# A change to a kernel

A Trainium2 kernel in raw Bass. Each change is traced through the code before it is run; then its result is given, and at the end why.

## The inputs

The reference program's inputs, by name, type and shape:

~~~text
x: float32 [6250, 512]
src: int32 [106250]
dst: int32 [106250]
L0_gnn_Wq: float32 [512, 512]
L0_gnn_Wk: float32 [512, 512]
L0_gnn_Wv: float32 [512, 512]
L0_gnn_Wo: float32 [512, 512]
L0_gnn_ln1_g: float32 [512]
L0_gnn_ln1_b: float32 [512]
L0_gnn_ln2_g: float32 [512]
L0_gnn_ln2_b: float32 [512]
L0_gnn_W1: float32 [512, 256]
L0_gnn_b1: float32 [256]
L0_gnn_W2: float32 [256, 512]
L0_gnn_b2: float32 [512]
~~~

## The kernel

This version passes the check below. Parts that the changes do not touch are left out, as marked.

~~~python
import concourse.bass as bass
from concourse import mybir
from contextlib import ExitStack
N, E, DM, H, DFF = 6250, 106250, 512, 8, 256
DK = DM // H
P = 128
GT = 8
NSLOT = 3
GROUPS = 105
TILES = GROUPS * GT
BLOCKS, BROWS = 7, 120
FULL_ROWS = E // P
TAIL = E % P
LAST_ROWS = FULL_ROWS - (BLOCKS - 1) * BROWS
NT = (N + P - 1) // P
LAST_START = N - P
W = DM + 2 * H
# ... lines 18 to 23 left out
FAR = 1.0e6
EPS = 1e-5
assert TILES * P >= E and GROUPS % NSLOT == 0 and BLOCKS * BROWS == TILES
# ... lines 27 to 33 left out
def build(nc, x, src, dst, Wq, Wk, Wv, Wo, ln1_g, ln1_b, ln2_g, ln2_b, W1, b1, W2, b2, out):
# ... lines 35 to 37 left out
    with ExitStack() as ctx:
        def sb(name, shape, dt=f32, scope=ctx):
            return scope.enter_context(nc.sbuf_tensor(name, shape, dt))
# ... lines 41 to 56 left out
        parts = dram("parts", [TILES * FEW + 1, W])
        more_parts = dram("more_parts", [TILES * MORE, W])
        firsts = dram("firsts", [TILES + 1, W])
        bank = [ctx.enter_context(nc.psum_tensor(f"bank{i}", [P, 512], f32)) for i in range(8)]
# ... lines 61 to 63 left out
        iota_row = sb("iota_row", [P, P])
        edge_nodes = sb("edge_nodes", [P, TILES, 2], i32)
        edge_runs = sb("edge_runs", [P, TILES, 2])
        run_nodes = sb("run_nodes", [P, GROUPS], i32)
# ... lines 68 to 74 left out
        with ExitStack() as st:
# ... lines 76 to 89 left out
            run_turn = sb("run_turn", [GROUPS, P], f32, st)
# ... lines 91 to 93 left out
            last_f = sb("last_f", [P, GROUPS, GT], f32, st)
# ... lines 95 to 97 left out
            null_row = sb("null_row", [1, W], f32, st)
# ... lines 99 to 111 left out
            with nc.Block() as block:
                @block.sync
                def _(sp):
                    sp.wait_ge(padded, 2)
                    for dram_list, rows in ((src, src_i), (dst, dst_i)):
                        whole = (BLOCKS - 1) * BROWS * P
                        sp.dma_start(rows[:, 0:BLOCKS - 1, :], dram_list[0:whole].rearrange(
                            "(b p j) -> p b j", p=BROWS, j=P)).then_inc(edges_in, 16)
                        sp.dma_start(rows[0:LAST_ROWS, BLOCKS - 1, :], dram_list[whole:FULL_ROWS * P].rearrange(
# ... lines 121 to 136 left out
                def _(g):
# ... lines 138 to 143 left out
                    chain(g.iota(iota_row[:, :], pattern=[[1, P]], base=0, channel_multiplier=0,
# ... lines 145 to 157 left out
                def _(v):
# ... lines 159 to 162 left out
                    v.memset(null_row[:, DM + H:W], -BIG).then_inc(rows_ready, 1)
# ... lines 164 to 189 left out
                    for r in range(FEW):
                        chain(v.scalar_tensor_tensor(out=hit[:, :, :], in0=runs[:, :, :], scalar=float(r),
                                                     in1=begin_dst[:, :, :], op0=ALU.is_equal, op1=ALU.mult))
# ... lines 193 to 209 left out
                    half = TILES // 2
                    chain(v.tensor_copy(first_dst[:, 0:half], bank[2][:, 0:half]))
                    chain(v.tensor_copy(first_dst[:, half:TILES], bank[3][:, 0:half]))
                    chain(v.tensor_tensor(out=last_f[96:P, :, :],
                                          in0=edge_runs[96:P, :, 0].rearrange("p (g t) -> p g t", t=GT),
                                          in1=group_runs[96:P, :].unsqueeze(1).to_broadcast([32, GROUPS, GT]),
                                          op=ALU.subtract))
# ... lines 217 to 220 left out
                    chain(v.tensor_copy(run_nodes[:, :], bank[4][:, 0:GROUPS]))
                @block.tensor
                def _(pe):
# ... lines 224 to 232 left out
                    half = TILES // 2
                    pe.matmul(bank[2][:, 0:half], ones_row[:, :], first_row[:, 0:half], start=True, stop=True)
                    pe.matmul(bank[3][:, 0:half], ones_row[:, :], first_row[:, half:TILES], start=True,
                              stop=True).then_inc(spread, 1)
                    pe.wait_ge(runs_back, 16)
                    pe.transpose(bank[4][:, 0:GROUPS], run_turn[:, :], ident[0:GROUPS, 0:GROUPS]).then_inc(runs_turned, 1)
        end_of_stage()
        with ExitStack() as st:
# ... lines 241 to 272 left out
            def steps(eng, one):
                one(0, 0)
                one(1, 1)
                with eng.Fori(2, NT - 2, 2) as t:
                    one(t, 0)
                    one(t + 1, 1)
                one(NT - 1, 0)
            def nth(t, par):
                return t - par + 2
            with nc.Block() as block:
# ... lines 283 to 345 left out
                def _(act):
                    def evacuate(t, par):
                        late = not isinstance(t, int) or t >= 2
                        act.wait_ge(qkv_done, 3 * t + 1)
                        if late:
                            act.wait_ge(q_stored[par], 8 * nth(t, par) - 16)
                        act.activation(q_out[par][:, 0:DM], bank[2 + 3 * par][:, :], ACT.Copy,
                                       scale=1.0 / DK ** 0.5).then_inc(q_ready, 1)
                        act.wait_ge(qkv_done, 3 * t + 2)
                        if late:
                            act.wait_ge(kv_stored[par], 8 * nth(t, par) - 16)
                        act.activation(kv_out[par][:, 0:DM], bank[3 + 3 * par][:, :], ACT.Copy).then_inc(k_ready, 1)
                        act.wait_ge(qkv_done, 3 * t + 3)
                        act.activation(kv_out[par][:, DM:2 * DM], bank[4 + 3 * par][:, :], ACT.Copy).then_inc(v_ready, 1)
                    steps(act, evacuate)
                @block.vector
                def _(v):
# ... lines 363 to 368 left out
                    def q_remainder(t, par):
                        v.wait_ge(q_ready, t + 1)
                        v.scalar_tensor_tensor(out=q_out[par][:, DM:2 * DM], in0=bank[2 + 3 * par][:, :],
                                               scalar=1.0 / DK ** 0.5, in1=q_out[par][:, 0:DM].bitcast(f32),
                                               op0=ALU.mult, op1=ALU.subtract).then_inc(q_rest, 1)
                    def count_tiles(t, par):
# ... lines 375 to 379 left out
                        chain(v.tensor_copy(counts[:, ds(t, 1), 0:2], cnt[par][:, :].unsqueeze(1)))
# ... lines 381 to 384 left out
                    def count_runs(t, par):
# ... lines 386 to 390 left out
                        chain(v.tensor_copy(counts[:, ds(t, 1), 2:4], cnt[par][:, :].unsqueeze(1)))
# ... lines 392 to 419 left out
                    chain(v.tensor_tensor(out=used[:, :, 0], in0=used[:, :, 0], in1=used[:, :, 2], op=ALU.subtract))
# ... lines 421 to 442 left out
        with ExitStack() as st:
# ... lines 444 to 449 left out
            runs_g = [sb(f"g_runs_g{i}", [P, GT, 2], f32, st) for i in range(NSLOT)]
# ... lines 451 to 454 left out
            zm = [sb(f"g_zm{i}", [P, GT, 2 * H], f32, st) for i in range(NSLOT)]
            wv = [sb(f"g_wv{i}", [P, DM], f32, st) for i in range(4)]
            pick = [sb(f"g_pick{i}", [P, P], f32, st) for i in range(4)]
            part_sb = [sb(f"g_part_sb{i}", [P, W], f32, st) for i in range(4)]
# ... lines 459 to 474 left out
            pick_ready = sem("g_pick_ready")
            wv_ready = sem("g_wv_ready")
            sums_done = sem("g_sums_done")
            zsum_done = sem("g_zsum_done")
            part_ready = sem("g_part_ready")
# ... lines 480 to 484 left out
            def group_steps(eng, one):
                for s in range(NSLOT):
                    one(s, s)
                with eng.Fori(NSLOT, GROUPS - NSLOT + 1, NSLOT) as s:
                    for k in range(NSLOT):
                        one(s + k, k)
# ... lines 491 to 494 left out
            with nc.Block() as block:
# ... lines 496 to 518 left out
                def _(v):
                    with v.If(v.value_load(most_runs[P - 1:P, 0:1]) >= FEW):
# ... lines 521 to 553 left out
                        def subtract(s, k):
                            m = bank[4][:, 0:GT * H].rearrange("p (t h) -> p t h", t=GT)
                            v.wait_ge(peak_back, s + 1)
                            if late(s, NSLOT):
                                v.wait_ge(z_ready, s - (NSLOT - 1))
                                v.wait_ge(zsum_done, (s - (NSLOT - 1)) * GT)
                            v.tensor_tensor(out=below_peak[k][:, :, :], in0=score[k][:, :, :], in1=m,
                                            op=ALU.subtract).then_inc(below_ready, 1)
                            v.tensor_copy(runs_g[k][:, :, :], edge_runs[:, ds(s * GT, GT), :]).then_inc(runs_ready, 1)
                            v.wait_ge(runs_ready, s + 1)
                            v.tensor_tensor(out=zm[k][:, :, H:2 * H], in0=m,
                                            in1=runs_g[k][:, :, 1:2].to_broadcast([P, GT, H]), op=ALU.mult).then_inc(m_ready, 1)
                        def weigh(s, k, j):
                            if late(s, 1) or j >= 4:
                                v.wait_ge(zsum_done, s * GT + (j - 3))
                            v.tensor_scalar(out=pick[j % 4][:, :], in0=iota_row[:, :], scalar1=float(FEW * j),
                                            scalar2=runs_g[k][:, j, 0:1], op0=ALU.add, op1=ALU.is_equal).then_inc(pick_ready, 1)
                            if j == 0:
                                v.wait_ge(z_ready, s + 1)
                            v.tensor_tensor(out=wv[j % 4][:, :].rearrange("p (h d) -> p h d", h=H),
                                            in0=kv[k][:, j, DM:2 * DM].rearrange("p (h d) -> p h d", h=H),
                                            in1=zm[k][:, j, 0:H].unsqueeze(2).to_broadcast([P, H, DK]),
                                            op=ALU.mult).then_inc(wv_ready, 1)
                        def step(s, k, r, rp):
                            score_it = not isinstance(s, int) or s < GROUPS
                            weigh_it = late(s, 1)
                            p = (k - 1) % NSLOT
                            after = {1: lambda: scans(s - 1, p, rp), 3: lambda: subtract(s - 1, p)}
# ... lines 582 to 584 left out
                            for j in range(GT):
# ... lines 586 to 589 left out
                                if weigh_it:
                                    if j in after:
                                        after[j]()
                                    for i in take.get(j, ()):
                                        weigh(s - 1, p, i)
                        for s in range(NSLOT):
                            step(s, s, 16, 16)
                        with v.Fori(1, GROUPS // NSLOT) as i:
                            for k in range(NSLOT):
                                step(i * NSLOT + k, k, i * 16 + 16, i * 16 if k == 0 else i * 16 + 16)
                        step(GROUPS, 0, 0, 16 * (GROUPS // NSLOT))
                @block.tensor
                def _(pe):
                    with pe.If(pe.value_load(most_runs[P - 1:P, 0:1]) >= FEW):
# ... lines 604 to 616 left out
                        def sums(s, k, j):
                            pe.wait_ge(wv_ready, s * GT + (j + 1))
                            if late(s, 1) or j >= 2:
                                pe.wait_ge(part_ready, s * (2 * GT) + (2 * j - 2))
                            if j == 0:
                                pe.wait_ge(m_ready, s + 1)
                            pe.matmul(bank[j % 2][:, :], pick[j % 4][:, :], wv[j % 4][:, :], start=True,
                                      stop=True).then_inc(sums_done, 1)
                            pe.matmul(bank[5 + j % 2][:, 0:2 * H], pick[j % 4][:, :], zm[k][:, j, :], start=True,
                                      stop=True).then_inc(zsum_done, 1)
                        def step(s, k):
                            if not isinstance(s, int) or s < GROUPS:
                                pass
                            p = (k - 1) % NSLOT
                            if late(s, 1):
                                turn_scores(s - 1, p)
                                turn_back(s - 1, p)
                                for j in range(GT):
                                    sums(s - 1, p, j)
                        for s in range(NSLOT):
                            step(s, s)
                        with pe.Fori(NSLOT, GROUPS - NSLOT + 1, NSLOT) as s:
                            for k in range(NSLOT):
                                step(s + k, k)
                        step(GROUPS, 0)
                @block.scalar
                def _(act):
                    with act.If(act.value_load(most_runs[P - 1:P, 0:1]) >= FEW):
                        def exps(s, k):
                            act.wait_ge(below_ready, s + 1)
                            if late(s, NSLOT):
                                act.wait_ge(zsum_done, (s - (NSLOT - 1)) * GT)
                            act.activation(zm[k][:, :, 0:H], below_peak[k][:, :, :], ACT.Exp).then_inc(z_ready, 1)
                        def evacuate(s, k, j, r):
                            act.wait_ge(sums_done, s * GT + (j + 1))
                            if r is not None:
                                act.wait_ge(part_out[j % 4], r)
                                act.wait_ge(part_more[j % 4], r)
                            act.activation(part_sb[j % 4][:, 0:DM], bank[j % 2][:, :], ACT.Copy).then_inc(part_ready, 1)
                            act.wait_ge(zsum_done, s * GT + (j + 1))
                            act.activation(part_sb[j % 4][:, DM:W], bank[5 + j % 2][:, 0:2 * H], ACT.Copy).then_inc(part_ready, 1)
                        def step(s, k):
                            exps(s, k)
                            for j in range(GT):
                                r = s * 32 + 16 * (j // 4) if late(s, 1) or j >= 4 else None
                                evacuate(s, k, j, r)
                        group_steps(act, step)
                @block.sync
                def _(sp):
                    with sp.If(sp.value_load(most_runs[P - 1:P, 0:1]) >= FEW):
# ... lines 667 to 670 left out
                        def store(s, k, j):
                            run = sp.value_load(last_run[P - 1:P, ds(s * GT + j, 1)])
                            sp.wait_ge(part_ready, s * (2 * GT) + (2 * j + 2))
                            sp.dma_start(parts[ds((s * GT + j) * FEW, FEW), :], part_sb[j % 4][0:FEW, :]).then_inc(part_out[j % 4], 16)
                            sp.dma_start(more_parts[ds((s * GT + j) * MORE, MORE), :], part_sb[j % 4][FEW:P, :],
                                         cond=run >= FEW, cond_hint=False).then_inc(part_more[j % 4], 16)
                        load_breaks(0, 0)
                        def step(s, k):
                            nxt = (k + 1) % NSLOT
                            if not isinstance(s, int) or s + 1 < GROUPS:
# ... lines 681 to 685 left out
                        with sp.Fori(NSLOT, GROUPS - 2 * NSLOT + 1, NSLOT) as s:
                            for k in range(NSLOT):
                                step(s + k, k)
                        for k in range(NSLOT):
                            step(GROUPS - NSLOT + k, k)
# ... lines 691 to 694 left out
        with ExitStack() as st:
            three = lambda name, shape, dt=f32: [sb(f"{name}{i}", shape, dt, st) for i in range(NSLOT)]
            kv = three("kv", [P, GT, 2 * DM])
            q_g = three("q_g", [P, 2 * DM], f32r)
            key_row = three("key_row", [1, GT * P], bf16)
            idx = three("idx", [P, GT, 1], i32)
            q_idx = three("q_idx", [P, 1], i32)
            away = [sb(f"away{h}", [P, GT // 2 * P], bf16, st) for h in range(2)]
            expand = [[sb(f"expand{i}_{h}", [P, GT // 2 * P], f32r, st) for h in range(2)] for i in range(NSLOT)]
            prod = three("prod", [P, DM])
            score = three("score", [P, GT, H])
            runs_g = three("runs_g", [P, GT, 2])
            breaks_g = three("breaks_g", [GT * H, 132])
            up = sb("up", [GT * H, P], f32, st)
# ... lines 709 to 718 stand in the diff
            q_clear, idx_ready, issue = sem("q_clear"), sem("idx_ready"), sem("issue")
            key_spread, away_ready, expand_ready, expanded = (
                sem("key_spread"), sem("away_ready"), sem("expand_ready"), sem("expanded"))
            prod_done, score_done, score_turned = sem("prod_done"), sem("score_done"), sem("score_turned")
            up_done, peak_done, peak_back = sem("up_done"), sem("peak_done"), sem("peak_back")
            below_ready, m_ready, z_ready, runs_ready = sem("below_ready"), sem("m_ready"), sem("z_ready"), sem("runs_ready")
            pick_ready, wv_act, wv_pool, wv_dve = sem("pick_ready"), sem("wv_act"), sem("wv_pool"), sem("wv_dve")
            sums_done, zsum_done, part_ready, pe_turn = sem("sums_done"), sem("zsum_done"), sem("part_ready"), sem("pe_turn")
# ... lines 727 to 736 stand in the diff
                    return not isinstance(self.s, int) or self.s >= n
# ... lines 738 to 751 stand in the diff
                @block.sync
                def _(sp):
                    def load_keys(a):
                        if a.past(NSLOT):
                            sp.wait_ge(key_spread, a.s * 2 - 2 * (NSLOT - 1))
                        sp.dma_start(key_row[a.slot][:, :], key_rows[ds(a.tiles(0), GT), :].rearrange(
                            "t e -> (t e)").unsqueeze(0)).then_inc(key_in[a.slot], 16)
                    def step(i, k):
                        a, c, e = Group(i, k, AHEAD), Group(i, k, 0), Group(i, k, -BEHIND)
                        if a.exists:
                            load_keys(a)
                        if c.exists:
                            if c.past(NSLOT):
# ... lines 765 to 767 left out
                        if e.exists:
                            sp.wait_ge(part_ready, e.s * 2 + 2)
                            sp.dma_start(parts[ds(e.s * P, P), :], part_sb[e.slot][:, :]).then_inc(part_out[e.slot], 16)
                    with usual(sp):
                        for k in range(AHEAD):
                            load_keys(Group(0, k, 0))
                        run_steps(sp, step)
                        for n in range(NSLOT):
                            sp.wait_ge(part_out[n], 16 * (GROUPS // NSLOT))
                @block.gpsimd
                def _(g):
                    def gather_queries(a, top):
                        if a.past(NSLOT):
                            g.wait_ge(prod_done, a.tiles(-(NSLOT - 1) * GT))
                            g.sem_inc(issue, 1)
                        g.tensor_copy(q_idx[a.slot][:, :], run_nodes[:, ds(a.s, 1)]).then_inc(idx_ready, 1)
                        g.tensor_copy(idx[a.slot][:, :, :], edge_nodes[:, ds(a.tiles(0), GT), 0:1]).then_inc(idx_ready, 1)
# ... lines 785 to 790 left out
                    def gather(a, j, top):
                        if a.past(NSLOT):
                            g.wait_ge(sums_done, a.tiles(j + 1 - NSLOT * GT))
# ... lines 794 to 797 left out
                    def weigh(b, j):
                        g.wait_ge(z_ready, b.s + 1)
                        if b.past(1):
                            g.wait_ge(sums_done, b.tiles(j + 1 - GT))
                        g.tensor_tensor(out=heads(wv[j][:, :]), in0=heads(kv[b.slot][:, j, DM:2 * DM]),
                                        in1=zm[b.slot][:, j, 0:H].unsqueeze(2).to_broadcast([P, H, DK]),
                                        op=ALU.mult).then_inc(wv_pool, 1)
                    def step(i, k, top):
                        a, b = Group(i, k, 1), Group(i, k, -1)
                        if a.exists:
                            gather_queries(a, top)
                        plan = (0, 1, 2, 3, "w1", 4, "w3", 5, 6, "w5", 7)
                        for p in plan:
                            if isinstance(p, int):
                                if a.exists:
                                    gather(a, p, top)
                            elif b.exists:
                                weigh(b, int(p[1]))
                    with usual(g):
# ... lines 817 to 820 left out
                        first = Group(0, 0, 0)
# ... lines 822 to 826 left out
                def _(act):
                    def make_expand(a, h):
                        act.wait_ge(key_spread, a.s * 2 + (h + 1))
                        if a.past(1):
                            act.wait_ge(expand_ready, a.s * 2 + (h - 1))
                        act.activation(away[h][:, :], KEY[:, :], ACT.Abs, bias=minus_p[:, 0:1]).then_inc(away_ready, 1)
                        act.wait_ge(away_ready, a.s * 2 + (h + 1))
                        if a.past(NSLOT):
                            act.wait_ge(expanded, a.tiles(4 * h + 4 - NSLOT * GT))
                        act.activation(expand[a.slot][h][:, :], away[h][:, :], ACT.Relu, bias=1.0,
                                       scale=-1.0).then_inc(expand_ready, 1)
                    def weigh(b, n):
                        j = ACT_TILES[n]
                        if n == 0:
                            act.wait_ge(z_ready, b.s + 1)
                        if b.past(1):
                            act.wait_ge(sums_done, b.tiles(j + 1 - GT))
                        for h in range(H):
                            cols = slice(h * DK, (h + 1) * DK)
                            last = act.activation(wv[j][:, cols], kv[b.slot][:, j, DM + h * DK:DM + (h + 1) * DK], ACT.Copy,
                                                  scale=zm[b.slot][:, j, h:h + 1])
                        last.then_inc(wv_act, 1)
                    def evacuate(e):
# ... lines 850 to 863 stand in the diff
                                act.wait_ge(zsum_done, b.tiles(-(NSLOT - 1) * GT))
# ... lines 865 to 877 stand in the diff
                        make_expand(first, 0)
                        make_expand(first, 1)
                        run_steps(act, step)
                @block.tensor
                def _(pe):
                    def spread_keys(a, h):
                        if h == 0:
                            pe.wait_ge(key_in[a.slot], a.landed)
                        if a.past(1) or h == 1:
                            pe.wait_ge(away_ready, a.s * 2 + h)
                        n = GT // 2 * P
                        pe.matmul(KEY[:, :], ones_b[:, :], key_row[a.slot][:, h * n:(h + 1) * n], start=True,
                                  stop=True).then_inc(key_spread, 1)
                    def expand_queries(c, j):
# ... lines 892 to 896 left out
                        if c.past(1) or j >= 2:
                            pe.wait_ge(prod_done, c.tiles(j - 1))
                        pe.matmul(EXPANDED[j % 2][:, :], expand[c.slot][h][:, m * P:(m + 1) * P], q_g[c.slot][:, 0:DM],
                                  start=True, stop=False)
                        pe.matmul(EXPANDED[j % 2][:, :], expand[c.slot][h][:, m * P:(m + 1) * P], q_g[c.slot][:, DM:2 * DM],
                                  start=False, stop=True).then_inc(expanded, 1)
                    def turn_scores(b):
                        pe.wait_ge(score_done, b.tiles(GT))
                        if b.past(1):
                            pe.wait_ge(up_done, b.s)
                        pe.sem_inc(pe_turn, 1)
                        pe.transpose(TURNS[0:GT * H, 0:P], score[b.slot][:, :, :].rearrange("p t h -> p (t h)"),
                                     ident[:, :]).then_inc(score_turned, 1)
                    def turn_back(b):
                        pe.wait_ge(peak_done, b.s + 1)
                        if b.past(1):
                            pe.wait_ge(m_ready, b.s)
                        pe.sem_inc(pe_turn, 1)
                        pe.transpose(TURNS[:, P:P + GT * H], peak[:, :], ident[0:GT * H, 0:GT * H]).then_inc(peak_back, 1)
                    def sums(b, j):
# ... lines 917 to 935 stand in the diff
                                spread_keys(a, int(p[1]))
                            if p[0] == "s" and b.exists:
                                sums(b, int(p[1]))
                            if p == "T" and b.exists:
                                turn_scores(b)
                            if p == "B" and b.exists:
                                turn_back(b)
                    with usual(pe):
                        first = Group(0, 0, 0)
                        spread_keys(first, 0)
                        spread_keys(first, 1)
                        run_steps(pe, step)
                @block.vector
                def _(v):
                    def product(c, j):
                        v.wait_ge(kv_in[c.slot][j], c.landed)
                        v.wait_ge(expanded, c.tiles(j + 1))
                        if c.past(1) or j >= 3:
                            v.wait_ge(score_done, c.tiles(j - 2))
                        v.tensor_tensor(out=prod[(c.slot * GT + j) % 3][:, :], in0=kv[c.slot][:, j, 0:DM],
                                        in1=EXPANDED[j % 2][:, :], op=ALU.mult).then_inc(prod_done, 1)
                    def reduce(c, j):
                        v.wait_ge(prod_done, c.tiles(j + 1))
                        if j == 0 and c.past(NSLOT):
# ... lines 960 to 962 left out
                    def scans(b):
                        v.wait_ge(score_turned, b.s + 1)
                        v.wait_ge(breaks_in[b.slot], b.landed)
                        if b.past(1):
                            v.wait_ge(peak_done, b.s)
                        v.tensor_tensor_scan(out=up[:, :], data0=breaks_g[b.slot][:, 0:P], data1=TURNS[0:GT * H, 0:P],
                                             initial=-BIG, op0=ALU.add, op1=ALU.max).then_inc(up_done, 1)
                        v.wait_ge(up_done, b.s + 1)
                        if b.past(1):
                            v.wait_ge(peak_back, b.s)
                        v.tensor_tensor_scan(out=peak[:, ::-1], data0=breaks_g[b.slot][:, 1:P + 1][:, ::-1],
                                             data1=up[:, ::-1], initial=-BIG,
                                             op0=ALU.add, op1=ALU.max).then_inc(peak_done, 1)
                    def subtract(b):
                        m = TURNS[:, P:P + GT * H].rearrange("p (t h) -> p t h", t=GT)
                        v.wait_ge(peak_back, b.s + 1)
                        if b.past(NSLOT):
                            v.wait_ge(z_ready, b.s - (NSLOT - 1))
                            v.wait_ge(zsum_done, b.tiles(-(NSLOT - 1) * GT))
                        v.tensor_tensor(out=below_peak[b.slot][:, :, :], in0=score[b.slot][:, :, :], in1=m,
                                        op=ALU.subtract).then_inc(below_ready, 1)
# ... lines 984 to 994 stand in the diff
                            v.wait_ge(sums_done, b.tiles(j + 1 - GT))
                        v.tensor_tensor(out=heads(wv[j][:, :]), in0=heads(kv[b.slot][:, j, DM:2 * DM]),
                                        in1=zm[b.slot][:, j, 0:H].unsqueeze(2).to_broadcast([P, H, DK]),
                                        op=ALU.mult).then_inc(wv_dve, 1)
                    def step(i, k):
                        b, c = Group(i, k, -1), Group(i, k, 0)
                        if c.exists:
                            product(c, 0)
                        for j in range(GT):
                            if c.exists:
                                if j + 1 < GT:
                                    product(c, j + 1)
                                reduce(c, j)
                            if not b.exists:
                                continue
                            if j == 0:
                                v.tensor_copy(runs_g[b.slot][:, :, :],
# ... lines 1012 to 1023 stand in the diff
        with ExitStack() as st:
            crow = sb("crow", [BROWS, BLOCKS, W], f32, st)
            orow = sb("orow", [BROWS, BLOCKS, W], f32, st)
            CT = [sb(f"CT{c}", [P, TILES], f32, st) for c in range(4)]
            zT = sb("zT", [H, TILES], f32, st)
            mT = sb("mT", [H, TILES], f32, st)
            same = sb("same", [H, TILES], f32, st)
            penal = sb("penal", [H, TILES], f32, st)
            mrun = sb("mrun", [H, TILES], f32, st)
            keep = sb("keep", [H, TILES], f32, st)
# ... lines 1034 to 1048 left out
            half = TILES // 2
            with nc.Block() as block:
# ... lines 1051 to 1066 left out
                def _(pe):
                    pe.wait_ge(c_in, 16)
                    for b in range(BLOCKS):
# ... lines 1070 to 1075 left out
                        pe.transpose(bank[2 + b % 2][0:H, 256:256 + BROWS], crow[:, b, DM + H:W],
# ... lines 1077 to 1080 left out
                    for c in range(4):
                        if c >= 1:
                            pe.wait_ge(run_ready, c)
                        for a, rows in enumerate((keep, take)):
                            for i in range(2):
                                last = pe.matmul(bank[4 + 2 * a + i][:, 0:half], head_of[:, c * P:(c + 1) * P],
                                                 rows[:, i * half:(i + 1) * half], start=True, stop=True)
# ... lines 1088 to 1103 left out
                def _(v):
# ... lines 1105 to 1114 left out
                    chain(v.tensor_tensor(out=same[:, 1:TILES], in0=first_dst[0:H, 1:TILES],
                                          in1=first_dst[0:H, 0:TILES - 1], op=ALU.is_equal))
# ... lines 1117 to 1121 left out
                    chain(v.tensor_tensor(out=keep[:, 1:TILES], in0=mrun[:, 0:TILES - 1], in1=mrun[:, 1:TILES],
                                          op=ALU.subtract))
                    v.tensor_scalar(out=keep[:, :], in0=keep[:, :], scalar1=0.0, scalar2=None,
                                    op0=ALU.min).then_inc(diff_ready, 1)
                    v.tensor_tensor(out=take[:, :], in0=mT[:, :], in1=mrun[:, :], op=ALU.subtract).then_inc(diff_ready, 1)
# ... lines 1127 to 1130 left out
                    for c in range(4):
                        v.wait_ge(spread4, c + 1)
                        for i in range(2):
                            cols = slice(i * half, (i + 1) * half)
                            chain(v.tensor_tensor(out=CT[c][:, cols], in0=CT[c][:, cols], in1=bank[6 + i][:, 0:half],
                                                  op=ALU.mult))
                        chain(v.tensor_tensor_scan(out=CT[c][:, 0:half], data0=bank[4][:, 0:half], data1=CT[c][:, 0:half],
                                                   initial=0.0, op0=ALU.mult, op1=ALU.add))
                        v.tensor_tensor_scan(out=CT[c][:, half:TILES], data0=bank[5][:, 0:half],
                                             data1=CT[c][:, half:TILES], initial=CT[c][:, half - 1:half],
# ... lines 1141 to 1143 left out
                    for b in range(BLOCKS):
                        v.wait_ge(back, b + 1)
                        chain(v.tensor_copy(orow[:, b, 0:DM], bank[b % 2][0:BROWS, :]))
                        v.tensor_copy(orow[:, b, DM:W], bank[2 + b % 2][0:BROWS, 0:2 * H]).then_inc(back_taken, 1)
        end_of_stage()
        with ExitStack() as st:
# ... lines 1150 to 1158 left out
            pa, pb = ring(2, "pa", [P, W]), ring(2, "pb", [P, W])
# ... lines 1160 to 1165 left out
            x1 = ring(2, "x1_", [P, DM])
# ... lines 1167 to 1188 left out
            STEPS = NT + NORM3
            RING5 = 4
            def loop5(eng, one, chain=None, per=0):
                for s in range(2 * RING5):
                    one(s, s % RING5)
                before = chain.n if chain else 0
                with eng.Fori(2 * RING5, NT - RING5, RING5) as s:
                    for k in range(RING5):
                        if chain:
                            chain.base, chain.n = (s + k - 2 * RING5) * per + before, 0
                        one(s + k, k)
# ... lines 1200 to 1202 left out
                for s in range(NT - 1, STEPS):
                    one(s, s % RING5)
# ... lines 1205 to 1213 left out
            with nc.Block() as block:
                @block.sync
                def _(sp):
# ... lines 1217 to 1221 left out
                    for n, a in (("g1", ln1_g), ("h1", ln1_b), ("g2", ln2_g), ("h2", ln2_b), ("b2", b2)):
                        sp.dma_start(vec[n][:, :], a.unsqueeze(0).to_broadcast([P, DM])).then_inc(w5_in, 16)
# ... lines 1224 to 1243 left out
                def _(g):
# ... lines 1245 to 1281 left out
                    def step(s, k):
# ... lines 1283 to 1287 left out
                        if on(s - NORM1):
                            gain(0, s - NORM1, x1[(k - NORM1) % 2], vec["g1"], vec["h1"], x1_ready)
# ... lines 1290 to 1293 left out
                def _(pe):
# ... lines 1295 to 1299 left out
                    def step(s, k):
                        tf, qf = s - FEED, (k - FEED) % 2
                        ta, qa = s - ATTEND, (k - ATTEND) % 2
                        if on(tf):
# ... lines 1304 to 1306 left out
                            turn(x1[qf], 1, x1_turned)
# ... lines 1308 to 1337 left out
                def _(act):
                    act.wait_ge(w5_in, 9 * 16)
                    def evacuate(t, dst_, bk, turned, used_, ready):
                        act.wait_ge(turned, t + 1)
                        if from_tile(t, 2):
                            act.wait_ge(used_, t - 1)
                        act.activation(dst_[:, :, :], bank[bk][:, :].rearrange("p (c n) -> p c n", c=4),
                                       ACT.Copy).then_inc(ready, 1)
# ... lines 1346 to 1351 left out
                    def step(s, k):
                        tf, qf = s - FEED, (k - FEED) % 2
                        if on(tf):
                            evacuate(tf, x1T[qf], 1, x1_turned, h_done, x1T_ready)
                        t, q = s - ATTEND, (k - ATTEND) % 2
                        if on(t):
                            evacuate(t, aT[q], 0, a_turned, o_done, aT_ready)
# ... lines 1359 to 1366 left out
                        if on(t):
                            if from_tile(t, 2):
                                act.wait_ge(x1_turned, t - 1)
                            norm(0, t, q, r1[q], x1[q], x1b_ready, t - 1)
# ... lines 1371 to 1384 left out
                def _(v):
# ... lines 1386 to 1389 left out
                    wide = lambda a: a.unsqueeze(2).to_broadcast([P, H, DK])
# ... lines 1391 to 1399 left out
                    def compare(t, q):
# ... lines 1401 to 1403 left out
                        chain(v.tensor_tensor(out=top_m[q][:, :], in0=pa[q][:, DM + H:W], in1=pb[q][:, DM + H:W], op=ALU.max))
                        chain(v.tensor_tensor(out=diff[q][:, 0, :], in0=pa[q][:, DM + H:W], in1=top_m[q][:, :],
                                              op=ALU.subtract))
                        v.tensor_tensor(out=diff[q][:, 1, :], in0=pb[q][:, DM + H:W], in1=top_m[q][:, :],
                                        op=ALU.subtract).then_inc(diff5, 1)
                    def merge(t, q):
# ... lines 1410 to 1415 left out
                        chain(v.tensor_tensor(out=wgt[q][:, :, :], in0=wgt[q][:, :, :],
                                              in1=zz[q][:, 1:2, :].to_broadcast([P, 2, H]), op=ALU.mult))
# ... lines 1418 to 1425 left out
                    def step(s, k):
# ... lines 1427 to 1451 left out
                        if on(t):
# ... lines 1453 to 1455 left out
                            v.tensor_tensor(out=x1b[(k - NORM1) % 4][:, :], in0=x1[q][:, :], in1=vec["b2"][:, :],
# ... lines 1457 to 1479 left out
~~~

## The check

Each version is built for the chip and then run in the instruction-level simulator with its race detector on. The run must end, and the outputs must be finite and agree with the reference within bounds. A version can fail by a data race, a semaphore race, a deadlock, NaN or inf, wrong values, a read of memory that it has not written, or a refusal by the build. The simulator fills memory that was never written with NaN and refuses most reads of bytes that still belong to an earlier tile.

## Change 1, to the kernel above

~~~diff
--- before.py
+++ after.py
@@ -709,10 +709,10 @@
             peak = sb("peak", [GT * H, P], f32, st)
             below_peak = three("below_peak", [P, GT, H])
             zm = three("zm", [P, GT, 2 * H])
-            pick = [sb(f"pick{j}", [P, P], f32, st) for j in range(GT)]
+            pick = three("pick", [P, GT, P])
             wv = [sb(f"wv{j}", [P, DM], f32, st) for j in range(GT)]
             part_sb = three("part_sb", [P, W])
-            KEY, EXPANDED, SUMS, SMALL, TURNS = bank[0], bank[1:3], bank[3:6], bank[6], bank[7]
+            KEY, TURNS, EXPANDED, SUMS, SMALL = bank[0], bank[1], bank[2:4], bank[4:6], bank[6:8]
             kv_in = [[sem(f"kv_in{i}_{j}") for j in range(GT)] for i in range(NSLOT)]
             q_in, key_in, breaks_in, part_out = (
                 [sem(f"{n}{i}") for i in range(NSLOT)] for n in ("q_in", "key_in", "breaks_in", "part_out"))
@@ -727,10 +727,12 @@
             ACT_TILES, POOL_TILES, DVE_TILES = (0, 2, 4, 6), (1, 3, 5), (7,)
             AHEAD, BEHIND = 2, 2
             STEPS = GROUPS + BEHIND
+            UNROLL = NSLOT * 2
             heads = lambda a: a.rearrange("p (h d) -> p h d", h=H)
             class Group:
                 def __init__(self, i, k, d):
-                    self.s, self.slot, self.round = i * NSLOT + k + d, (k + d) % NSLOT, i + (k + d) // NSLOT
+                    self.s, self.slot, self.half = i * UNROLL + k + d, (k + d) % NSLOT, (k + d) % 2
+                    self.round = i * 2 + (k + d) // NSLOT
                     self.exists = not isinstance(i, int) or 0 <= self.s < GROUPS
                     self.landed = self.round * 16 + 16
                 def past(self, n):
@@ -738,14 +740,14 @@
                 def tiles(self, n):
                     return self.s * GT + n
             def run_steps(eng, one):
-                for k in range(NSLOT):
+                for k in range(UNROLL):
                     one(0, k)
-                whole = (GROUPS - AHEAD) // NSLOT
+                whole = (GROUPS - AHEAD) // UNROLL
                 with eng.Fori(1, whole) as i:
-                    for k in range(NSLOT):
+                    for k in range(UNROLL):
                         one(i, k)
-                for s in range(whole * NSLOT, STEPS):
-                    one(s // NSLOT, s % NSLOT)
+                for s in range(whole * UNROLL, STEPS):
+                    one(s // UNROLL, s % UNROLL)
             def usual(eng):
                 return eng.If(eng.value_load(most_runs[P - 1:P, 0:1]) < FEW)
             with nc.Block() as block:
@@ -850,14 +852,15 @@
                         act.wait_ge(sums_done, e.tiles(GT))
                         if e.past(NSLOT):
                             act.wait_ge(part_out[e.slot], e.round * 16)
-                        act.activation(part_sb[e.slot][:, 0:DM], SUMS[e.slot][:, :], ACT.Copy).then_inc(part_ready, 1)
+                        act.activation(part_sb[e.slot][:, 0:DM], SUMS[e.half][:, :], ACT.Copy).then_inc(part_ready, 1)
                         act.wait_ge(zsum_done, e.tiles(GT))
-                        act.activation(part_sb[e.slot][:, DM:W], SMALL[:, e.slot * 64:e.slot * 64 + 2 * H],
+                        act.activation(part_sb[e.slot][:, DM:W], SMALL[e.half][:, 0:2 * H],
                                        ACT.Copy).then_inc(part_ready, 1)
                     def step(i, k):
                         a, b, e = Group(i, k, 1), Group(i, k, -1), Group(i, k, -BEHIND)
-                        if e.exists:
-                            evacuate(e)
+                        if a.exists:
+                            make_expand(a, 0)
+                            make_expand(a, 1)
                         if b.exists:
                             act.wait_ge(below_ready, b.s + 1)
                             if b.past(NSLOT):
@@ -865,13 +868,10 @@
                             act.activation(zm[b.slot][:, :, 0:H], below_peak[b.slot][:, :, :], ACT.Exp).then_inc(z_ready, 1)
                             weigh(b, 0)
                             weigh(b, 1)
-                        if a.exists:
-                            make_expand(a, 0)
+                        if e.exists:
+                            evacuate(e)
                         if b.exists:
                             weigh(b, 2)
-                        if a.exists:
-                            make_expand(a, 1)
-                        if b.exists:
                             weigh(b, 3)
                     with usual(act):
                         first = Group(0, 0, 0)
@@ -917,19 +917,21 @@
                         for tiles, weighed in ((ACT_TILES, wv_act), (POOL_TILES, wv_pool), (DVE_TILES, wv_dve)):
                             if j in tiles:
                                 pe.wait_ge(weighed, b.s * len(tiles) + (tiles.index(j) + 1))
-                        pe.wait_ge(pick_ready, b.tiles(j + 1))
                         if j == 0:
+                            pe.wait_ge(pick_ready, b.s + 1)
                             pe.wait_ge(m_ready, b.s + 1)
-                            if b.past(NSLOT):
-                                pe.wait_ge(part_ready, b.s * 2 - 2 * (NSLOT - 1))
-                        pe.matmul(SUMS[b.slot][:, :], pick[j][:, :], wv[j][:, :], start=j == 0,
+                            if b.past(2):
+                                pe.wait_ge(part_ready, b.s * 2 - 2)
+                        pe.matmul(SUMS[b.half][:, :], pick[b.slot][:, j, :], wv[j][:, :], start=j == 0,
                                   stop=j == GT - 1).then_inc(sums_done, 1)
-                        pe.matmul(SMALL[:, b.slot * 64:b.slot * 64 + 2 * H], pick[j][:, :], zm[b.slot][:, j, :], start=j == 0,
+                        pe.matmul(SMALL[b.half][:, 0:2 * H], pick[b.slot][:, j, :], zm[b.slot][:, j, :], start=j == 0,
                                   stop=j == GT - 1).then_inc(zsum_done, 1)
                     def step(i, k):
-                        a, b, c = Group(i, k, 1), Group(i, k, -1), Group(i, k, 0)
-                        plan = "x0 x1 T x2 B x3 x4 k0 s0 x5 s1 s2 x6 k1 s3 s4 x7 s5 s6 s7"
+                        a, b, c, e = Group(i, k, 1), Group(i, k, -1), Group(i, k, 0), Group(i, k, -BEHIND)
+                        plan = "x0 k0 x1 T e4 x2 k1 B e5 x3 e6 x4 e7 x5 s0 x6 s1 x7 s2 s3"
                         for p in plan.split():
+                            if p[0] == "e" and e.exists:
+                                sums(e, int(p[1]))
                             if p[0] == "x" and c.exists:
                                 expand_queries(c, int(p[1]))
                             if p[0] == "k" and a.exists:
@@ -984,11 +986,12 @@
                         v.tensor_tensor(out=zm[b.slot][:, :, H:2 * H], in0=m,
                                         in1=runs_g[b.slot][:, :, 1:2].to_broadcast([P, GT, H]),
                                         op=ALU.mult).then_inc(m_ready, 1)
-                    def make_pick(b, j):
-                        if b.past(1):
-                            v.wait_ge(zsum_done, b.tiles(j + 1 - GT))
-                        v.tensor_scalar(out=pick[j][:, :], in0=iota_row[:, :], scalar1=runs_g[b.slot][:, j, 0:1],
-                                        scalar2=None, op0=ALU.is_equal).then_inc(pick_ready, 1)
+                    def make_picks(b):
+                        if b.past(NSLOT):
+                            v.wait_ge(zsum_done, b.tiles(-(NSLOT - 1) * GT))
+                        v.tensor_tensor(out=pick[b.slot][:, :, :], in0=iota_row[:, :].unsqueeze(1).to_broadcast([P, GT, P]),
+                                        in1=runs_g[b.slot][:, :, 0:1].to_broadcast([P, GT, P]),
+                                        op=ALU.is_equal).then_inc(pick_ready, 1)
                     def weigh(b, j):
                         v.wait_ge(z_ready, b.s + 1)
                         if b.past(1):
@@ -1012,12 +1015,13 @@
                                               edge_runs[:, ds(b.tiles(0), GT), :]).then_inc(runs_ready, 1)
                                 v.wait_ge(runs_ready, b.s + 1)
                                 scans(b)
+                            if j == 1:
+                                subtract(b)
                             if j == 2:
-                                subtract(b)
-                            make_pick(b, j)
-                        if b.exists:
-                            for j in DVE_TILES:
-                                weigh(b, j)
+                                make_picks(b)
+                            if j == 5:
+                                for t in DVE_TILES:
+                                    weigh(b, t)
                     with usual(v):
                         run_steps(v, step)
         end_of_stage()
~~~

### Trace

1. Hunks in order.
   - `pick` changes from eight [P,P] tiles to three [P,GT,P] tiles. The banks are renamed: KEY 0, TURNS 1, EXPANDED 2-3, SUMS 4-5, SMALL 6-7.
   - `UNROLL = 6`; `Group` gains `half`, and `s` and `round` are rewritten; `run_steps` goes by 6.
   - ACT `evacuate` reads SUMS/SMALL by `half`. ACT order becomes expand, exp, weigh 0/1, evacuate, weigh 2/3.
   - PE `sums`: one `pick_ready` per group, the `part_ready` wait moves to distance 2, and tiles 4-7 run one step later as `e4..e7`.
   - DVE: `make_picks` is one instruction, `subtract` moves to j=1, picks to j=2, and `weigh` of tile 7 to j=5.

2. Space. `pick` grows from 8*512 = 4096 to 3*4096 = 12288 bytes per partition.
   - The printed tiles of this scope: kv 98304, q_g 12288, key_row 6144, idx and q_idx 108, away 2048, expand 12288, prod 6144, score 768, runs_g 192, breaks_g 1584, up and peak 1024, below_peak 768, zm 1536, pick 12288, wv 16384, part_sb 6336. Sum: 178204.
   - Printed outer tiles: edge_nodes and edge_runs 13440, run_nodes 420, iota_row 512. Total: 192576.
   - The Trainium skill's SBUF page gives about 208 KiB usable, 212992 bytes. That leaves 20416 for `first_dst`, `last_run`, `ident` and other tiles on lines left out. Two 840-wide 4-byte tiles take 6720. No overflow shows, though the total cannot be closed.

3. Indices. `s = 6i+k+d`, so s%3 = (k+d)%3, s%2 = (k+d)%2 and s//3 = 2i+(k+d)//3; negative k+d also fits under floor division.
   - `whole` = 103//6 = 17. The peeled steps are 0..5, `Fori(1, 17)` gives 6..101, and the tail gives 102..106 as (17,0)..(17,4). STEPS = 107, so each step occurs once.
   - At step 101 the furthest group is 103, which exists. At i=1, k=0, d=-2 the group is 4, so the symbolic `past(3)` being true is right.
   - The final `part_out` wait of 16*35 = 560 still matches 35 groups per slot.

4. Do the delayed sums break accumulation? At step s PE runs group s-2 tiles 4-7, then group s-1 tiles 0-3.
   - The bank order is therefore group g tiles 0-3 at step g+1 and tiles 4-7 at step g+2, then group g+1's first tiles in the other bank. `start=j == 0` clears only its own bank.
   - The Trainium skill's PSUM page says a first matmul clears the bits of the whole 2 KiB bank in the written quadrants. Separate banks for SUMS and for SMALL keep the open group intact.

5. Bank reuse. Group b writes the bank last used by b-2.
   - `part_ready` rises by 2 per group, so `b.s * 2 - 2` = 2(b-1) means groups 0..b-2 are fully copied. For b=2 it is 2: group 0 is out. Groups 0 and 1 need no wait.
   - ACT reads group s-2's banks while PE writes those of s-1, which are different banks. No collision.
   - KEY is guarded by `away_ready`, EXPANDED by `prod_done`.

6. TURNS: may T overwrite what `subtract` reads? T(b) waits `score_done` at b.tiles(8), from the last reduce in DVE step b. `subtract(b-1)` stands earlier in that step, now at j=1, and DVE is a strict FIFO. B(b) also waits `m_ready, b.s`. After B(b), the readers at j=1 wait `peak_back`. These accesses are ordered.

7. `pick` slot. `make_picks(b)` waits `zsum_done` at 8b-16 = 8(b-2), so group b-3, the slot's last user, is fully read. Example b=3: 8, group 0 done. This covers tiles 4-7 despite their delay.
   - The input `runs_g` was waited on by `runs_ready, b.s + 1` at j=0. Before that copy reuses a slot, DVE has passed the tile-7 wait of group b-1, `sums_done` >= 8(b-1); those sums needed the picks of b-3.
   - PE sees `pick_ready` >= b+1 at tile 0; tiles 4-7 follow on the same PE stream.
   - Shapes: iota [P,1,P] and runs [P,GT,1] both broadcast to [P,8,128], fp32 in SBUF at partition 0. The result is the same comparison as before, so the values agree.

8. `wv`, `zm`, `kv`. Each weigh of tile j waits `b.tiles(j + 1 - GT)`, which is the previous group's tile j; the sums count keeps group-major order, so the formula holds.
   - Tile 4 of b=5 waits for 37, the sum of group 4 tile 4, run as e4 in step 6.
   - `zm[b.slot]` is rewritten after `zsum_done` 8(b-2), both in DVE and in ACT, so group b-3 is finished.
   - Gather of a=s+1 tile j waits 8(s-2)+j+1, group s-2's tile j. For j=4 that is e4 of the same PE step.

9. Is there a cycle in a middle step, say s=10 (a=11, b=9, c=10, e=8)?
   - PE x0 needs DVE products of group 9; k0 needs `away_ready` 22, from ACT step 9. x1 follows the last of those products; T needs `score_done` 80, from DVE step 9.
   - e4 needs `wv_act` 8*4+3 = 35, from ACT step 9 after evacuate(7), which needs `sums_done` 64. PE supplied that as e7 in step 9.
   - x2 needs `prod_done` 81; k1 needs `away_ready` 23 from ACT's first expand, which needs only k0. B needs DVE `scans(9)`, which needs T.
   - DVE product 2 needs x2, and `subtract(9)` needs B. e5 needs Pool's w5 of step 9; x3 and x4 need products 1 and 2, both issued before `subtract`. e7 needs DVE's tile 7 of group 8, from step 9.

10. Continuing: ACT passes `make_expand(11,1)` after k1, exp after `subtract`, weighs tiles 0 and 2 (waiting 65 and 67, both from PE step 9), then evacuates 8 on `sums_done` 72 after e7.
   - s0 needs `wv_act` 37, `pick_ready` 10 from j=2 (after product 3, which needs x3), `m_ready` 10 and `part_ready` 16, groups 0..7 evacuated. All are upstream.
   - DVE at j=5 needs x6, which follows s0, and then `sums_done` 72, given by e7. PE's s1 and s3 do not need tile 7.
   - Pool: gathers 0-3 wait 65..68, then w1; gather 4 waits 69 (e4), then w3; gathers 5 and 6 wait 70 and 71. w3 precedes s3 without needing s3. No cycle appears.

11. SP at step s loads keys for s+2 and, on lines partly left out, breaks for s, before its `part_ready` wait for s-2. That wait is met by ACT step s, which needs keys of s+1, loaded at SP step s-1. No loop.

12. Ends. Step 0: neither b nor e exists. Step 1: b=0 sums tiles 0-3; step 2: e=0 sums 4-7, then evacuate(0) on 8. Step 105: b=104, no c, yet DVE still does scans, subtract, picks and weigh at j=0,1,2,5. Step 106: e4..e7 of 104, evacuate, store. ACT's two last weighs of 104 fall in step 105, before they are needed.

13. Lines left out include Pool's `top` handling and part of the gathers, `expand_queries` waits, part of DVE's `reduce`, and the breaks load. The diff leaves them alone and their group arithmetic passes through `Group`; none can be judged further. The larger unroll adds instructions; the Trainium skill does not say how many registers the wait expressions may take.

14. Weighing: no fault was found. The riskiest new access is PE reading `pick` and writing the two-deep SUMS/SMALL banks across two steps; `zsum_done, b.tiles(-(NSLOT - 1) * GT)` and `part_ready, b.s * 2 - 2` close it. The remaining risk is space or registers on unseen lines. The forecast is that the version will pass.

Verdict before the run: it passes the check (chance of passing: 82 in 100).

### Result

The version passed the check.

## Why change 1 passed

A near version failed with a data race:

~~~text
PsumBankConflict: PSUM bank conflict (core 0): PE WRITE(bank6) and the earlier Activation READ(bank6) both use PSUM bank 6, partitions 0-31, and nothing orders them: the earlier instruction is Activation instruction #215 and engine PE is only synchronized with Activation instructions through #205.
Prior Instruction I-5084 : ACT Activation wait:S[zsum_done]>=8 out=[dt.float32@part_sb0_set+512:[[528, 128], [1, 16]]] in=[dt.float32@bank6_set:[[512, 128], [1, 16]], 0, 1, 0] func=ActivationFunctionType.Copy  update:S[part_ready]++1
[cut]
~~~

From that version to this one:

~~~diff
--- before.py
+++ after.py
@@ -713,5 +713,5 @@
             wv = [sb(f"wv{j}", [P, DM], f32, st) for j in range(GT)]
             part_sb = three("part_sb", [P, W])
-            KEY, EXPANDED, SUMS, SMALL, TURNS = bank[0], bank[1:3], bank[3:6], bank[6], bank[7]
+            KEY, TURNS, EXPANDED, SUMS, SMALL = bank[0], bank[1], bank[2:4], bank[4:6], bank[6:8]
             kv_in = [[sem(f"kv_in{i}_{j}") for j in range(GT)] for i in range(NSLOT)]
             q_in, key_in, breaks_in, part_out = (
@@ -728,8 +728,10 @@
             AHEAD, BEHIND = 2, 2
             STEPS = GROUPS + BEHIND
+            UNROLL = NSLOT * 2
             heads = lambda a: a.rearrange("p (h d) -> p h d", h=H)
             class Group:
                 def __init__(self, i, k, d):
-                    self.s, self.slot, self.round = i * NSLOT + k + d, (k + d) % NSLOT, i + (k + d) // NSLOT
+                    self.s, self.slot, self.half = i * UNROLL + k + d, (k + d) % NSLOT, (k + d) % 2
+                    self.round = i * 2 + (k + d) // NSLOT
                     self.exists = not isinstance(i, int) or 0 <= self.s < GROUPS
                     self.landed = self.round * 16 + 16
@@ -739,12 +741,12 @@
                     return self.s * GT + n
             def run_steps(eng, one):
-                for k in range(NSLOT):
+                for k in range(UNROLL):
                     one(0, k)
-                whole = (GROUPS - AHEAD) // NSLOT
+                whole = (GROUPS - AHEAD) // UNROLL
                 with eng.Fori(1, whole) as i:
-                    for k in range(NSLOT):
+                    for k in range(UNROLL):
                         one(i, k)
-                for s in range(whole * NSLOT, STEPS):
-                    one(s // NSLOT, s % NSLOT)
+                for s in range(whole * UNROLL, STEPS):
+                    one(s // UNROLL, s % UNROLL)
             def usual(eng):
                 return eng.If(eng.value_load(most_runs[P - 1:P, 0:1]) < FEW)
@@ -851,7 +853,7 @@
                         if e.past(NSLOT):
                             act.wait_ge(part_out[e.slot], e.round * 16)
-                        act.activation(part_sb[e.slot][:, 0:DM], SUMS[e.slot][:, :], ACT.Copy).then_inc(part_ready, 1)
+                        act.activation(part_sb[e.slot][:, 0:DM], SUMS[e.half][:, :], ACT.Copy).then_inc(part_ready, 1)
                         act.wait_ge(zsum_done, e.tiles(GT))
-                        act.activation(part_sb[e.slot][:, DM:W], SMALL[:, e.slot * 64:e.slot * 64 + 2 * H],
+                        act.activation(part_sb[e.slot][:, DM:W], SMALL[e.half][:, 0:2 * H],
                                        ACT.Copy).then_inc(part_ready, 1)
                     def step(i, k):
@@ -919,9 +921,9 @@
                             pe.wait_ge(pick_ready, b.s + 1)
                             pe.wait_ge(m_ready, b.s + 1)
-                            if b.past(NSLOT):
-                                pe.wait_ge(part_ready, b.s * 2 - 2 * (NSLOT - 1))
-                        pe.matmul(SUMS[b.slot][:, :], pick[b.slot][:, j, :], wv[j][:, :], start=j == 0,
+                            if b.past(2):
+                                pe.wait_ge(part_ready, b.s * 2 - 2)
+                        pe.matmul(SUMS[b.half][:, :], pick[b.slot][:, j, :], wv[j][:, :], start=j == 0,
                                   stop=j == GT - 1).then_inc(sums_done, 1)
-                        pe.matmul(SMALL[:, b.slot * 64:b.slot * 64 + 2 * H], pick[b.slot][:, j, :], zm[b.slot][:, j, :], start=j == 0,
+                        pe.matmul(SMALL[b.half][:, 0:2 * H], pick[b.slot][:, j, :], zm[b.slot][:, j, :], start=j == 0,
                                   stop=j == GT - 1).then_inc(zsum_done, 1)
                     def step(i, k):
~~~

The riskiest spot is the small accumulator. ACT now issues `evacuate(e)` after `weigh(b, 0)` and `weigh(b, 1)`, so the `wv_act` wait at tile 0 no longer tells PE that the previous group was copied out. Before change 1, `evacuate(e)` came first on ACT's in-order queue, and PE's `wv_act` wait covered it, even with one `SMALL` bank.

The near version already has the new order but keeps `SMALL` as bank 6, with groups at `e.slot * 64`. Its message names the read of group 0: `part_sb0`, `zsum_done>=8`, bank 6. The PE write is likely group 1's tile 0, in other columns of that bank. Its `part_ready` wait exists only under `b.past(NSLOT)`. PE knows ACT only through #205. Counting back from #215 (SUMS copy, then eight activations of tile 2), #205 is likely tile 0's last activation, which raises `wv_act`.

The passing version puts group 1 in bank 7 through `SMALL[b.half]`. `UNROLL = NSLOT * 2` keeps slot and parity fixed in the loop. Group 2 returns to bank 6 only after `pe.wait_ge(part_ready, b.s * 2 - 2)`, value 2: both copies of group 0.

The message supplies the rule that one bank and shared partitions suffice. The Trainium skill's PSUM page agrees: disjoint columns of one bank and quadrant still collide.

The trace in hindsight. The forecast was right. Step 5 decided it: the `part_ready` value 2 for group 2, and ACT reading group s-2 while PE writes group s-1 in the other bank. Step 4 supports it with separate SUMS and SMALL banks. The trace did not say that moving `evacuate` behind the first weighs removed the old `wv_act` cover, which is why the second bank is needed. Steps 2 and 13 left space and registers open, and step 13 also named left-out Pool, `expand_queries` and breaks lines; the pass settles these for the checker. Step 11's "breaks for s" rested on left-out lines. A run on the chip is not run.

To carry over. When a PSUM evacuation moves behind the instructions whose semaphore the next matmul waits on, check bank by bank what still orders read and write; separate columns of one bank and quadrant do not, so where nothing else orders the two, the next group needs another bank or quadrant, or a wait or barrier that covers the read.
